# A change to a kernel

A Trainium2 kernel in raw Bass. Each change is traced through the code before it is run; then its result is given, and at the end why.

## The inputs

From the reference program:

~~~python
kernel_name = 'mk_prb_d1_jaxref_r8_2254c7'
~~~

The reference program's inputs, by name, type and shape:

~~~text
L0_attn_x: float32 [2, 1024, 512]
L0_attn_wq_a: float32 [192, 512]
L0_attn_q_norm_w: float32 [192]
L0_attn_wq_b: float32 [6144, 192]
L0_attn_wkv_a: float32 [128, 512]
L0_attn_kv_norm_w: float32 [64]
L0_attn_wkv_b: float32 [8192, 64]
L0_attn_wo: float32 [512, 4096]
L0_ffn_w12: float32 [1024, 512]
L0_ffn_b12: float32 [1024]
L0_ffn_w3: float32 [512, 512]
L0_ffn_b3: float32 [512]
~~~

## The kernel

This version passes the check below. Parts that the changes do not touch are left out, as marked.

~~~python
import numpy as np
from contextlib import ExitStack
import concourse.bass as bass
from concourse import mybir
from concourse.alu_op_type import AluOpType as ALU
ACT = mybir.ActivationFunctionType
AX = mybir.AxisListType
F32 = mybir.dt.float32
F32R = mybir.dt.float32r
F16 = mybir.dt.float16
BF16 = mybir.dt.bfloat16
P = 128
B, S, H = 2, 1024, 512
NH, NOPE, ROPE, VD = 32, 128, 64, 128
QL, KVL = 192, 64
FF = 512
TOK = B * S
NT = TOK // P
ST = S // P
KH = H // P
LAT = QL + KVL + ROPE
PAIRS = NH // 2
SCALE = 1.0 / float(np.sqrt(np.float32(NOPE + ROPE)))
LN_EPS, RMS_EPS = 1e-5, 1e-6
LAT_SPAN, ROPE_SPAN, LEN_EPS = 8.0, 256.0, 1e-30
O_SPAN, W_SPAN = 4096.0, 32768.0
X_SPAN, H_SPAN = 1024.0, 32768.0
ds = bass.ds
def dense(nc, io, scr, res):
    lat_hi, lat_lo, key_hi, key_lo, ch, cl, q_scale = (
        res[n] for n in ("lat_hi", "lat_lo", "key_hi", "key_lo", "ch", "cl", "q_scale"))
    raw, wf, wh, wl, qf, rot, qh, ql, cosT, sinT, ident, ident_b, mask_b = (
        res[n] for n in ("raw", "wf", "wh", "wl", "qf", "rot", "qh", "ql", "cosT", "sinT", "ident", "ident_b", "mask_b"))
    w_in, absorb_mm, wlat_ready, wh_ready, wl_ready, proj_mm, proj_out, rot_in, rot_mul, rot_add, qh_ready, ql_ready = (
        res[n] for n in ("w_in", "absorb_mm", "wlat_ready", "wh_ready", "wl_ready", "proj_mm", "proj_out",
                         "rot_in", "rot_mul", "rot_add", "qh_ready", "ql_ready"))
    TC = 4
    NCH = NT // TC
    MT = FF // P
    PARTS = NT // 2
    SLOTS = 6 * NCH
    with ExitStack() as ctx:
        sb = lambda n, s, d: ctx.enter_context(nc.sbuf_tensor(n + "_sb", s, d))
        sem = lambda n: ctx.enter_context(nc.semaphore(n))
        turned = [ctx.enter_context(nc.psum_tensor(f"turned{i}", [P, 512], F32)) for i in range(2)]
        sums = [ctx.enter_context(nc.psum_tensor(f"latent{i}", [P, 512], F32)) for i in range(2)]
# ... lines 47 to 54 left out
        flat = lambda a, s: a.rearrange(s + " -> p (" + " ".join(s.split()[1:]) + ")")
# ... lines 56 to 60 left out
        ones, mask = sb("ones_a", [P, P], F32), sb("mask", [P, P], F32)
# ... lines 62 to 64 left out
        eps = sb("eps", [P, 3], F32)
# ... lines 66 to 75 left out
        both, reach, w3_sq, rho, kap, b2s = (sb(n, [P, MT], F32) for n in ("both", "reach", "w3_sq", "rho", "kap", "b2s"))
# ... lines 77 to 93 left out
        sq_ready, len_ready, inv_ready, scl_ready = (sem(n) for n in ("sq_ready", "len_ready", "inv_ready", "scl_ready"))
# ... lines 95 to 101 left out
        up_mm, gate_ready, hf_ready, hh_ready, hl_ready, down_mm, y_in, y_ready, y_out = (
            sem(n) for n in ("up_mm", "gate_ready", "hf_ready", "hh_ready", "hl_ready", "down_mm", "y_in", "y_ready", "y_out"))
        block = ctx.enter_context(nc.Block())
        half = ROPE // 2
        TURN_AT = {2: 2, 4: 3, 6: 4, 8: 5, 10: 6, 12: 7}
        LATENT_AT = {2 * i + 1: i for i in range(PARTS)}
        BACK_AT = {2 * i + 2: i for i in range(PARTS)}
# ... lines 109 to 118 left out
        def _(sp):
            def load_x(n):
                sp.dma_start(x[:, n % 2], io["x"][:, TC * n:TC * (n + 1), :]).then_inc(x_in[n % 2], 16)
            def load_stage(i, src, to):
                n = src.shape[1] * src.shape[2]
                sp.dma_start(stage[i][:, 0:n].rearrange("p (k c) -> p k c", k=src.shape[1]), src).then_inc(to, 16)
            def load_y(n):
                for t in range(TC):
                    sp.dma_start(y[:, t, :], io["x"][:, TC * n + t, :]).then_inc(y_in, 16)
            load_x(0)
            load_stage(2, io["w12"][:, 0:2, :], stage_in[2])
            load_stage(3, io["w12"][:, 2:4, :], stage_in[3])
            sp.dma_start(ident[:], io["ident"]).then_inc(ident_in, 16)
            sp.dma_start(b12[:], io["b12"]).then_inc(b_in, 16)
            sp.dma_start(wlat[:], io["w_lat"]).then_inc(lat_in, 16)
            sp.wait_ge(c_set, 1)
            for dst, src in ((cos[:], io["cos_tok"]), (sin[:], io["sin_tok"]), (wcol[0:KVL, 0:1], io["kvw"]),
                             (wcol[ROPE:P, 1:2], io["kvw"]), (wcol[:, 2:3], io["qnw0"]), (wcol[:, 3:4], io["qnw1"])):
                sp.dma_start(dst, src).then_inc(c_in, 16)
            load_stage(0, io["w_rope"], rope_in)
            load_stage(1, io["w3"], w3_in)
            load_x(1)
            sp.dma_start(raw[0][:].rearrange("p h c -> p (h c)"), io["wqk"][:, 0, :]).then_inc(w_in[0], 16)
            sp.dma_start(wf[0][:, :, KVL:KVL + 2 * ROPE], io["wqp"][:, 0, :, :]).then_inc(w_in[0], 16)
            sp.wait_ge(xt_mm, TC)
            load_x(2)
            for dst, src in ((sinT, "sinT"), (cosT, "cosT"), (mask, "mask")):
                sp.dma_start(dst[:], io[src]).then_inc(t_in, 16)
            sp.wait_ge(w3l_ready, MT)
            load_y(0)
            sp.wait_ge(xt_mm, 2 * TC)
            load_x(3)
            for n in range(NCH):
                for t in range(TC):
                    sp.wait_ge(y_ready, TC * n + t + 1)
                    sp.dma_start(scr["y"][:, TC * n + t, :], y[:, t, :]).then_inc(y_out, 16)
                if n + 1 < NCH:
                    sp.wait_ge(y_out, 16 * TC * (n + 1))
                    load_y(n + 1)
            sp.wait_ge(y_out, 16 * NT)
# ... lines 159 to 513 left out
        def _(pe):
# ... lines 515 to 553 left out
            def up(g):
# ... lines 555 to 564 left out
                for at_first, (part, k) in enumerate(order):
# ... lines 566 to 569 left out
                    hi, lo = xh[:, n % 2, k, :], xl[:, n % 2, k, :]
                    nc.tensor.matmul(out, w12h[:, k, at], hi, start=(k == 0), stop=False)
                    nc.tensor.matmul(out, w12h[:, k, at], lo, start=False, stop=False)
                    mm = nc.tensor.matmul(out, w12l[:, k, at], hi, start=False, stop=(k == KH - 1))
                mm.then_inc(up_mm, 1)
            def down(t):
# ... lines 576 to 582 left out
                for m in range(MT):
                    nc.tensor.matmul(out, hh[:, m, rows], w3h[:, m, :], start=(m == 0), stop=False)
                    nc.tensor.matmul(out, hh[:, m, rows], w3l[:, m, :], start=False, stop=False)
                    mm = nc.tensor.matmul(out, hl[:, m, rows], w3h[:, m, :], start=False, stop=(m == MT - 1))
# ... lines 587 to 592 left out
            for m in range(2 * MT):
                for k in range(KH):
                    mm = nc.tensor.matmul(sums[0][:, m:m + 1], squares[:, k, m * P:(m + 1) * P], one_b[:, 0:1], start=(k == 0), stop=(k == KH - 1))
# ... lines 596 to 598 left out
            for s in range(SLOTS):
# ... lines 600 to 625 left out
                if s == 3:
                    pe.wait_ge(w_in[0], 32)
                    pe.wait_ge(xl_ready, TC + 2)
                    for t in range(2):
                        for h in range(2):
                            at = slice(t * P + h * KVL, t * P + (h + 1) * KVL)
                            mm = nc.tensor.matmul(turned[0][:, at], raw[0][:, h, t * P:(t + 1) * P], raw[0][:, h, 2 * P:],
                                                  start=True, stop=True)
                    mm.then_inc(absorb_mm, 1)
                if s in PROJECT_AT:
# ... lines 636 to 640 left out
                    pe.wait_ge(xl_ready, min(s + 3, NT))
# ... lines 642 to 644 left out
def attention(nc, io, scr, res):
    lat_hi, lat_lo, key_hi, key_lo, ch, cl, q_scale, wo_out = (
        res[n] for n in ("lat_hi", "lat_lo", "key_hi", "key_lo", "ch", "cl", "q_scale", "wo_out"))
    qf, rot, qh, ql, cosT, sinT, ident, ident_b, mask_b = (
        res[n] for n in ("qf", "rot", "qh", "ql", "cosT", "sinT", "ident", "ident_b", "mask_b"))
    w_in, absorb_mm, wlat_ready, wh_ready, wl_ready, proj_mm, proj_out, rot_in, rot_mul, rot_add, qh_ready, ql_ready = (
        res[n] for n in ("w_in", "absorb_mm", "wlat_ready", "wh_ready", "wl_ready", "proj_mm", "proj_out",
                         "rot_in", "rot_mul", "rot_add", "qh_ready", "ql_ready"))
    BLK = 4
    WINS = B * PAIRS
# ... lines 655 to 660 stand in the diff
    with ExitStack() as ctx:
        sb = lambda n, s, d: ctx.enter_context(nc.sbuf_tensor(n + "_sb", s, d))
        sem = lambda n: ctx.enter_context(nc.semaphore(n))
        score_long = ctx.enter_context(nc.psum_tensor("score_long", [P, 4, 512], F32))
        score_short = ctx.enter_context(nc.psum_tensor("score_short", [P, 512], F32))
        flip = ctx.enter_context(nc.psum_tensor("flip", [P, 512], F32))
        acc = ctx.enter_context(nc.psum_tensor("acc", [P, 512], F32))
        proj = ctx.enter_context(nc.psum_tensor("proj", [P, 512], F32))
        absorbed, of_out = proj[:, 0:2 * P], proj[:, 2 * P:]
        raw = [res["raw"][0], sb("wqk1", [P, 2, 2 * P + KVL], F32)]
        wf = [res["wf"][0], sb("wq_f1", [P, 2, 2 * P], F32)]
        wh = [res["wh"][0], sb("wq_h1", [P, 2, 2 * P], F32R)]
        wl = [res["wl"][0], sb("wq_l1", [P, 2, 2 * P], F32R)]
        prob = [sb("prob_short", [P, 2, 512], F32), sb("prob_long", [P, 2, S], F32)]
        prob_hl = sb("prob_hl", [P, NHL, 2 * S], F16)
        prob_t = sb("prob_t", [P, NPT, 2 * ST, P], F16)
        pth, ptl = sb("pth_short", [P, NPS, 512], F16), sb("ptl_short", [P, NPS, 512], F16)
# ... lines 678 to 683 stand in the diff
            sem(n) for n in ("hi_ready", "lo_ready", "pv_mm", "rtot_ready", "o_ready"))
        flip_mm, pth_ready, ptl_ready = sem("flip_mm"), sem("pth_ready"), sem("ptl_ready")
        turn_in = [sem(f"turn_in{i}") for i in range(NPT)]
        o_out = [sem("o_out0"), sem("o_out1")]
        block = ctx.enter_context(nc.Block())
        def tile(s, kind):
            return ST - 1 - s % BLK if kind == LONG else s % BLK
        def score_of(s, kind):
            buffer = score_long[:, 2 * (s % 2):2 * (s % 2) + 2, :].rearrange("p b c -> p (b c)") if kind == LONG else score_short[:]
            return buffer[:, 0:width(s, kind)]
        def width(s, kind):
            return (tile(s, kind) + 1) * P
        PIECE = {0: (1, 3), 2: (2, 0), 4: (2, 1), 6: (2, 2)}
# ... lines 697 to 703 stand in the diff
            return 4 * pair + place if ahead and pair < WINS else None
        def high_at(s):
            pair = s // WIN + 1
            return [4 * pair + n for n in (HIGH_FIRST if pair == 1 else HIGH).get(s % WIN, ())] if pair < WINS else []
# ... lines 708 to 718 stand in the diff
                j = p % 2
                sp.dma_start(raw[j][:].rearrange("p h c -> p (h c)"), io["wqk"][:, p, :]).then_inc(w_in[j], 16)
                sp.dma_start(wf[j][:, :, KVL:KVL + 2 * ROPE], io["wqp"][:, p, :, :]).then_inc(w_in[j], 16)
            def load_wo(pair):
                heads = slice(2 * pair, 2 * pair + 2)
                sp.dma_start(wv[:], io["wv"][:, heads, :]).then_inc(wo_in, 16)
                sp.dma_start(wo[:], io["wo"][:, heads, :]).then_inc(wo_in, 16)
            def turn(s):
                sp.wait_ge(lo_ready, s + 1)
                if s >= NPT:
                    sp.wait_ge(pv_mm, s - NPT + 1)
                n = 2 * width(s, LONG)
                sp.dma_start_transpose(prob_t[:, s % NPT, 0:n // P, :], prob_hl[:, s % NHL, 0:n]).then_inc(turn_in[s % NPT], 16)
            def store(w):
                sp.wait_ge(o_ready, BLK * (w + 1))
                sp.dma_start(scr["o"][w // 2, w % 2], o[:, w % 2].rearrange("p t c -> p (t c)")).then_inc(o_out[w % 2], 16)
            load_w(1)
            sp.dma_start(kvw2[:], io["kvw2"]).then_inc(kvw2_in, 16)
            load_wo(0)
            load_w(2)
            for s in range(STEPS):
                w, u = s // WIN, s % WIN
                turn(s)
                if u == 4 and w % 2 == 1 and w + 1 < WINS:
                    sp.wait_ge(vo_mm, w + 1)
                    load_wo((w + 1) // 2)
                p = new_pair(w)
                if u == (7 if w else 3) and p is not None and p + 2 < PAIRS:
                    sp.wait_ge(wl_ready, p + 1)
# ... lines 748 to 756 stand in the diff
                j = p % 2
                pe.wait_ge(w_in[j], 32 * (p // 2 + 1))
                for t in range(2):
                    for h in range(2):
                        at = slice(t * P + h * KVL, t * P + (h + 1) * KVL)
                        mm = nc.tensor.matmul(absorbed[:, at], raw[j][:, h, t * P:(t + 1) * P], raw[j][:, h, 2 * P:],
                                              start=True, stop=True)
                mm.then_inc(absorb_mm, 1)
            def output_weights(w):
                pe.wait_ge(wo_in, 32 * (w // 2 + 1))
                for h in range(2):
                    mm = nc.tensor.matmul(of_out[h * KVL:(h + 1) * KVL, :], wv[:, h, :],
                                          wo[:, h, w % 2 * H // 2:(w % 2 + 1) * H // 2], start=True, stop=True)
                mm.then_inc(vo_mm, 1)
            def project(n):
# ... lines 772 to 776 left out
                for i, (w, t, q, kind) in enumerate(terms):
                    mm = nc.tensor.matmul(proj[:], w[j][:, t, cols], q[:, kind, at], start=(i == 0), stop=(i == 4))
                mm.then_inc(proj_mm, 1)
            def scores(s, kind):
                pair, head, i = s // WIN, s % WIN // BLK, tile(s, kind)
# ... lines 782 to 792 left out
                mm = nc.tensor.matmul(out[:, w - P:w], ident_b[:], mask_b[:], start=False, stop=True)
                mm.then_inc(score_mm[kind], 1)
            def transposes(s):
# ... lines 796 to 798 left out
                for j in range(tile(s, SHORT) + 1):
                    at = slice(j * P, (j + 1) * P)
                    mm = nc.tensor.transpose(flip[:, at], prob[SHORT][:, s % 2, at], ident[:])
                mm.then_inc(flip_mm, 1)
            def values(s):
                b = s // WIN % 2
                for kind in (SHORT, LONG):
                    if kind == LONG:
                        pe.wait_ge(turn_in[s % NPT], turned(s))
# ... lines 808 to 812 left out
                    for j in range(i + 1):
                        if kind == LONG:
                            hi, lo = prob_t[:, s % NPT, j, :], prob_t[:, s % NPT, i + 1 + j, :]
                        else:
                            hi, lo = pth[:, s % NPS, j * P:(j + 1) * P], ptl[:, s % NPS, j * P:(j + 1) * P]
                        high, low = ch[:, b * ST + j, 0:KVL + 1], cl[:, b * ST + j, :]
                        nc.tensor.matmul(acc[:, at:at + KVL + 1], hi, high, start=(j == 0), stop=False)
# ... lines 820 to 827 stand in the diff
                    if s >= 2:
                        pe.wait_ge(exp_ready[LONG], s - 1)
                    scores(s, LONG)
                    if s >= 1:
                        pe.wait_ge(exp_ready[SHORT], s)
                    scores(s, SHORT)
                if 1 <= s <= STEPS:
# ... lines 835 to 839 left out
                    values(t)
                if s in proj_steps:
                    n = piece_at(s)
                    if s != proj_steps[0]:
                        pe.wait_ge(*proj_read_out(proj_steps[proj_steps.index(s) - 1]))
                    if n is not None:
                        if n % 4 == 0:
# ... lines 847 to 855 stand in the diff
                act.wait_ge(shift_ready[kind], s + 1)
                if s >= 2:
                    act.wait_ge(lo_ready if kind == LONG else flip_mm, s - 1)
                nc.scalar.activation(prob[kind][:, s % 2, 0:width(s, kind)], score_of(s, kind), ACT.Exp,
                                     bias=shift[:, s % (2 * WIN), kind:kind + 1], scale=-1.0).then_inc(exp_ready[kind], 1)
            def high_long(s):
                if s >= NHL:
                    act.wait_ge(turn_in[(s - NHL) % NPT], turned(s - NHL))
                act.wait_ge(exp_ready[LONG], s + 1)
                n = width(s, LONG)
                nc.scalar.activation(prob_hl[:, s % NHL, 0:n], prob[LONG][:, s % 2, 0:n], ACT.Copy).then_inc(hi_ready, 1)
            def high_short(s):
                if s >= NPS:
                    act.wait_ge(pv_mm, s - NPS + 1)
                act.wait_ge(flip_mm, s + 1)
                n = width(s, SHORT)
                nc.scalar.activation(pth[:, s % NPS, 0:n], flip[:, 0:n], ACT.Copy).then_inc(pth_ready, 1)
            def query_high(n):
                p, c, h = n // 4, n // 2 % 2, n % 2
                act.wait_ge(rot_add, n + 1)
                nc.scalar.activation(qh[:, 2 * (p % 2) + h, c * 512:(c + 1) * 512], qf[:, c, h, :], ACT.Copy).then_inc(qh_ready, 1)
            def take(n):
                act.wait_ge(ql_ready, n - 3)
                act.wait_ge(proj_mm, n + 1)
                nc.scalar.activation(qf[:, n // 2 % 2, n % 2, :], proj[:], ACT.Copy,
                                     scale=q_scale[:, n % 2:n % 2 + 1]).then_inc(proj_out, 1)
            def weights_latent(p):
                act.wait_ge(absorb_mm, p + 1)
                nc.scalar.activation(wf[p % 2][:].rearrange("p t (a c) -> p t a c", c=KVL)[:, :, slice(0, 4, 3), :],
                                     absorbed.rearrange("p (t h c) -> p t h c", t=2, h=2), ACT.Copy).then_inc(wlat_ready, 1)
# ... lines 886 to 891 stand in the diff
                if s >= 1:
                    high_short(s - 1)
                exp(s, LONG)
                exp(s, SHORT)
                high_long(s)
                n = piece_at(s)
                if n is not None:
                    take(n)
# ... lines 900 to 913 stand in the diff
                c = k % 2
                pool.wait_ge(proj_out, 2 * k + 2)
                half = ROPE // 2
                for h, base in ((0, KVL), (1, 0)):
                    for to, of in ((base, base + half), (base + half, base)):
                        pool.dma_start(rot[to:to + half, c, :], qf[of:of + half, c, h, :]).then_inc(rot_in[c], 16)
            def query_low(k):
                p, c = k // 2, k % 2
                at = slice(c * 512, (c + 1) * 512)
                for h in range(2):
                    pool.wait_ge(qh_ready, 2 * k + h + 1)
                    nc.gpsimd.tensor_tensor(ql[:, 2 * (p % 2) + h, at], qf[:, c, h, :], qh[:, 2 * (p % 2) + h, at],
                                            ALU.subtract).then_inc(ql_ready, 1)
            for k in range(2, 2 * WINS):
                c = k % 2
                at = slice(c * 512, (c + 1) * 512)
                swap_halves(k)
                pool.wait_ge(rot_add, 2 * k)
                if k > 2:
                    query_low(k - 1)
                pool.wait_ge(rot_in[c], 64 * (k // 2 + 1))
                nc.gpsimd.tensor_tensor(rot[:, c, :], rot[:, c, :], sinT[:, at], ALU.mult).then_inc(rot_mul, 1)
                pool.wait_ge(rot_mul, 2 * k + 1)
                for h, rows in ((0, slice(KVL, P)), (1, slice(0, ROPE))):
                    op = nc.gpsimd.tensor_tensor(qf[rows, c, h, :], qf[rows, c, h, :], cosT[rows, at], ALU.mult)
                op.then_inc(rot_mul, 1)
                pool.wait_ge(rot_mul, 2 * k + 2)
                for h, rows in ((0, slice(KVL, P)), (1, slice(0, ROPE))):
# ... lines 942 to 947 stand in the diff
                dve.wait_ge(score_mm[kind], s + 1)
                nc.vector.tensor_reduce(shift[:, s % (2 * WIN), kind:kind + 1], score_of(s, kind), AX.X,
                                        ALU.min).then_inc(shift_ready[kind], 1)
            def low_long(s):
                dve.wait_ge(hi_ready, s + 1)
                n = width(s, LONG)
                nc.vector.tensor_tensor(prob_hl[:, s % NHL, n:2 * n], prob[LONG][:, s % 2, 0:n], prob_hl[:, s % NHL, 0:n],
                                        ALU.subtract).then_inc(lo_ready, 1)
            def low_short(s):
                dve.wait_ge(pth_ready, s + 1)
                n = width(s, SHORT)
                nc.vector.tensor_tensor(ptl[:, s % NPS, 0:n], flip[:, 0:n], pth[:, s % NPS, 0:n],
                                        ALU.subtract).then_inc(ptl_ready, 1)
            def weights_low(p):
                dve.wait_ge(wh_ready, p + 1)
                nc.vector.tensor_tensor(wl[p % 2][:], wf[p % 2][:], wh[p % 2][:].bitcast(F32),
                                        ALU.subtract).then_inc(wl_ready, 1)
            def outputs(s):
                w, u = s // WIN, s % WIN
                h = u // BLK
                slots = acc[:, 0:4 * SLOT].rearrange("p (a b c) -> p a b c", a=2, b=2)
                dve.wait_ge(pv_mm, s + 1)
                nc.vector.reciprocal(rtot[:], slots[:, :, :, KVL]).then_inc(rtot_ready, 1)
                if u == 1 and w >= 2:
                    dve.wait_ge(o_out[w % 2], 16 * (w // 2))
                dve.wait_ge(rtot_ready, s // 2 + 1)
                two = slice(0, 4, 3) if u % BLK < 2 else slice(1, 3)
# ... lines 975 to 980 stand in the diff
                    least(s, LONG)
                    least(s, SHORT)
                t = s - LAG
                if t >= 0 and t % 2 == 1:
                    outputs(t)
                if 1 <= s <= STEPS:
                    low_short(s - 1)
# ... lines 988 to 1123 stand in the diff
    with ExitStack() as ctx:
# ... lines 1125 to 1135 stand in the diff
                res[n] = [sb(f"{n}0", s, d)]
# ... lines 1137 to 1146 stand in the diff
    freqs = np.float32(1.0) / (10000.0 ** expo).astype(np.float32)
    ang = np.outer(np.arange(S, dtype=np.float32), freqs).astype(np.float32)
    cos, sin = np.cos(ang).astype(np.float32), np.sin(ang).astype(np.float32)
    cosT = np.concatenate([cos.T, cos.T])
    rot = np.concatenate([-sin.T, sin.T])
    tok = lambda a: np.ascontiguousarray(a.reshape(ST, P, half).transpose(1, 0, 2))
    future = np.arange(P)[None, :] > np.arange(P)[:, None]
# ... lines 1154 to 1160 left out
def _layout(x):
    a = {k: np.asarray(v) for k, v in x.items()}
    half = ROPE // 2
# ... lines 1164 to 1192 left out
def kernel(**inputs):
# ... lines 1194 to 1197 left out
    io = {k: nc.dram_tensor(k, v.shape, mybir.dt.from_np(v.dtype), kind="ExternalInput").ap()
          for k, v in arrays.items()}
    io["out"] = nc.dram_tensor("out", (P, NT, H), F32, kind="ExternalOutput").ap()
# ... lines 1201 to 1203 left out
~~~

## The check

Each version is built for the chip and then run in the instruction-level simulator with its race detector on. The run must end, and the outputs must be finite and agree with the reference within bounds. A version can fail by a data race, a semaphore race, a deadlock, NaN or inf, wrong values, a read of memory that it has not written, or a refusal by the build. The simulator fills memory that was never written with NaN and refuses most reads of bytes that still belong to an earlier tile. The race detector takes semaphore waits and drains, with what follows from them, as order. Queue order serves between TensorE's matmuls and transposes, except in the row-tile case below; on another engine it does not order a compute instruction's write after an earlier compute instruction's read, whatever the distance. It also counts as data races, when nothing orders them, two engines on one PSUM bank and 32-partition quadrant, reads included; two matmuls from different row tiles of one tiling mode into one bank and quadrant; and two Pool instructions in which different Q7 cores both read or both write the same 16 partitions, the cores being counted from each operand's start partition. A wait on an engine's compute instruction covers its earlier compute instructions. Most reads of SBUF or PSUM bytes last written under another tensor's name are refused, padding included.

## Change 1, to the kernel above

~~~diff
--- before.py
+++ after.py
@@ -655,6 +655,10 @@
     WIN = ST
     STEPS = WINS * WIN
     LAG = 5
+    CHUNKS, CP, G = 4, PAIRS // 4, 2
+    PG = PAIRS // G
+    UNITS = G * (NT - 1)
+    POOL_PAIRS = 8
     NHL, NPT, NPS = 4, 4, 5
     SLOT = KVL + 2
     SHORT, LONG = 0, 1
@@ -678,6 +682,30 @@
         shift, rtot = sb("shift", [P, 2 * WIN, 2], F32), sb("rtot", [P, 2, 2], F32)
         o = sb("o", [P, 2, ST, P], F32)
         wv, wo, kvw2 = sb("wv", [P, 2, KVL], F32), sb("wo", [P, 2, H], F32), sb("kvw2", [P, 1], F32)
+        wo_sq, junk = sb("wo_sq", [P, WINS], F32), sb("junk3", [P, H // 2], BF16)
+        sq, size, scale, inverse = (sb(n, [P, 1], F32) for n in ("sq", "size", "scale", "inverse"))
+        ones, eps = sb("ones", [P, P], F32), sb("eps3", [P, 1], F32)
+        flat = lambda a, s: a.rearrange(s + " -> p (" + " ".join(s.split()[1:]) + ")")
+        first_hi = sb("first_hi", [P, PAIRS, P], F16)
+        first_lo = flat(rot[:], "p c t").bitcast(F16).rearrange("p (q c) -> p q c", c=P)
+        woh, wol = (nc.alloc_sbuf_tensor_at(n, [P, PAIRS, H], F16, offset=res["lat_at"] + i * PAIRS * H * 2)
+                    for i, n in enumerate(("woh_sb", "wol_sb")))
+        even_o, odd_o = qf[:].rearrange("p c h t -> p c (h t)"), [
+            flat(a[:, 0:2, :], "p r t").bitcast(F32) for a in (qh, ql)]
+        y = [flat(a[:], "p t c") for a in wf]
+        b3 = flat(raw[1][:], "p h c")[:, 0:H]
+        sums = [score_long[:, 0, :], score_long[:, 1, :]]
+        norm, back = proj[:, 0:1], proj[:]
+        sq_ready, norm_mm, size_ready, scale_ready, set_ready = (
+            sem(n) for n in ("osq_ready", "norm_mm", "size_ready", "scale_ready", "set_ready"))
+        woh_ready, wol_ready, pool_scaled, pool_woh, pool_wol = (
+            sem(n) for n in ("woh_ready", "wol_ready", "pool_scaled", "pool_woh", "pool_wol"))
+        first_in, second_in, last_in, back_mm, bh_ready, bl_ready = (
+            sem(n) for n in ("first_in", "second_in", "last_in", "back_mm", "bh_ready", "bl_ready"))
+        tile_in = [[sem(f"tile_in{j}{g}") for g in range(G)] for j in range(2)]
+        sum_in, b3_in, y_init = [sem("sum_in0"), sem("sum_in1")], sem("b3_in"), sem("y_init")
+        oh_ready, ol_ready, sum_mm, y_ready, stored = (
+            sem(n) for n in ("oh_ready", "ol_ready", "sum_mm", "sum_ready", "out_stored"))
         kvw2_in, wo_in, vo_mm, wo_ready = sem("kvw2_in"), sem("wo_in"), sem("vo_mm"), sem("wo_ready")
         score_mm, shift_ready, exp_ready = ([sem(n + "_short"), sem(n + "_long")] for n in ("score", "shift", "exp"))
         hi_ready, lo_ready, pv_mm, rtot_ready, o_ready = (
@@ -697,7 +725,10 @@
         PIECE_FIRST = {0: (1, 2), 1: (1, 3), 4: (2, 0), 5: (2, 1), 7: (2, 2)}
         HIGH = {1: (0, 1), 5: (2, 3)}
         HIGH_FIRST = {3: (0, 1), 6: (2, 3)}
-        absorb_at, high_weights_at = lambda s: s % WIN == (2 if s < WIN else 3), lambda s: s % WIN == (3 if s < WIN else 5)
+        OUT_AT = {w * WIN + (3 if w else 2): w for w in range(WINS - 1)} | {(WINS - 2) * WIN + 5: WINS - 1}
+        absorb_at, high_weights_at = lambda s: s in OUT_AT, lambda s: s % WIN == (3 if s < WIN else 5)
+        SUM_AT, NORM_AT, SCALE_AT = STEPS - 10, STEPS - 9, STEPS - 8
+        BACK_AT = {STEPS - 5: 0, STEPS - 3: 1, STEPS - 1: 2, STEPS + 1: 3}
         def piece_at(s):
             ahead, place = (PIECE_FIRST if s < WIN else PIECE).get(s % WIN, (0, 0))
             pair = s // WIN + ahead
@@ -708,11 +739,17 @@
         proj_steps = [s for s in range(STEPS) if piece_at(s) is not None or absorb_at(s)]
         def proj_read_out(s):
             n = piece_at(s)
-            return (proj_out, n + 1) if n is not None else (wo_ready, s // WIN + 1)
+            return (proj_out, n + 1) if n is not None else (wo_ready, OUT_AT[s] + 1)
         def new_pair(w):
             p = 1 if w == 0 else (w + 3) // 2 if w % 2 == 1 else PAIRS
             return p if p < PAIRS else None
         turned = lambda s: 16 * (s // NPT + 1)
+        def unit_of(v):
+            return 1 + v // G, v % G
+        def o_of(t, g):
+            return even_o[:, g, :] if t % 2 == 0 else odd_o[g]
+        def o_in(t):
+            return 16 * (t // 2) if t % 2 == 0 else 32 + 16 * (t // 2)
         @block.sync
         def _(sp):
             def load_w(p):
@@ -748,9 +785,31 @@
                     load_w(p + 2)
                 if u == LAG and w >= 1:
                     store(w - 1)
-            store(WINS - 1)
-            for j in range(2):
-                sp.wait_ge(o_out[j], 16 * (WINS // 2))
+            def turn_unit(v):
+                tile_no, g = unit_of(v)
+                sp.wait_ge(ol_ready, v + 1)
+                if v < NPT:
+                    sp.wait_ge(pv_mm, STEPS + v - NPT + 1)
+                else:
+                    sp.wait_ge(sum_mm, tile_no - 1)
+                sp.dma_start_transpose(prob_t[:, v % NPT], prob_hl[:, v % NHL]).then_inc(turn_in[v % NPT], 16)
+            def load_tile(i):
+                b, at = i // ST, slice(i % ST * P, (i % ST + 1) * P)
+                if b == 1:
+                    sp.wait_ge(o_out[1], 16 * (WINS // 2))
+                for g in range(G):
+                    sp.dma_start(o_of(i, g).rearrange("p (q c) -> p q c", c=P),
+                                 scr["o"][g * PG:(g + 1) * PG, b, :, at].rearrange("q p c -> p q c")
+                                 ).then_inc(tile_in[i % 2][g], 16)
+            sp.wait_ge(back_mm, CHUNKS)
+            load_tile(2)
+            for i in range(1, NT):
+                for g in range(G):
+                    turn_unit(G * (i - 1) + g)
+                if i == 2:
+                    store(WINS - 1)
+                if i + 2 < NT:
+                    load_tile(i + 2)
         @block.tensor
         def _(pe):
             def absorb(p):
@@ -820,8 +879,56 @@
                         nc.tensor.matmul(acc[:, at:at + KVL], hi, low, start=False, stop=False)
                         mm = nc.tensor.matmul(acc[:, at:at + KVL + 1], lo, high, start=False, stop=(j == i))
                 mm.then_inc(pv_mm, 1)
+            def out_norm():
+                pe.wait_ge(set_ready, 2)
+                pe.wait_ge(sq_ready, 1)
+                pe.wait_ge(wo_ready, WINS)
+                nc.tensor.matmul(norm, ones[:], sq[:], start=True, stop=True).then_inc(norm_mm, 1)
+            def turn_back(c):
+                if c == 0:
+                    pe.wait_ge(size_ready, 1)
+                    pe.wait_ge(first_in, 16)
+                else:
+                    pe.wait_ge(bl_ready, c)
+                if c == CHUNKS // 2:
+                    pe.wait_ge(second_in, 16)
+                if c == CHUNKS - 1:
+                    pe.wait_ge(last_in, 16)
+                for k in range(CP):
+                    q = CP * c + k
+                    mm = nc.tensor.transpose(back[:, k * P:(k + 1) * P], o_of(0, q // PG)[:, q % PG * P:(q % PG + 1) * P], ident[:])
+                mm.then_inc(back_mm, 1)
+            def first_sums(c):
+                if c == 0:
+                    pe.wait_ge(exp_ready[LONG], STEPS - 1)
+                pe.wait_ge(bl_ready, c + 1)
+                for p in range(CP * c, CP * c + CP):
+                    if p < POOL_PAIRS:
+                        pe.wait_ge(pool_wol, p + 1)
+                    else:
+                        pe.wait_ge(wol_ready, p - POOL_PAIRS + 1)
+                    nc.tensor.matmul(sums[0], first_hi[:, p, :], woh[:, p, :], start=(p == 0), stop=False)
+                    nc.tensor.matmul(sums[0], first_hi[:, p, :], wol[:, p, :], start=False, stop=False)
+                    mm = nc.tensor.matmul(sums[0], first_lo[:, p, :], woh[:, p, :], start=False, stop=(p == PAIRS - 1))
+                if c == CHUNKS - 1:
+                    mm.then_inc(sum_mm, 1)
+            def tile_sums(i):
+                if i >= 2:
+                    pe.wait_ge(y_ready, i - 1)
+                for g in range(G):
+                    v = G * (i - 1) + g
+                    pe.wait_ge(turn_in[v % NPT], turned(STEPS + v))
+                    for k in range(PG):
+                        p = g * PG + k
+                        hi, lo = prob_t[:, v % NPT, k, :], prob_t[:, v % NPT, PG + k, :]
+                        nc.tensor.matmul(sums[i % 2], hi, woh[:, p, :], start=(p == 0), stop=False)
+                        nc.tensor.matmul(sums[i % 2], hi, wol[:, p, :], start=False, stop=False)
+                        mm = nc.tensor.matmul(sums[i % 2], lo, woh[:, p, :], start=False, stop=(p == PAIRS - 1))
+                mm.then_inc(sum_mm, 1)
             for s in range(STEPS + LAG):
                 w, u = s // WIN, s % WIN
+                if STEPS <= s < STEPS + CHUNKS:
+                    first_sums(s - STEPS)
                 if s < STEPS:
                     if u == 0 and w >= 1:
                         pe.wait_ge(ql_ready, 4 * (w + 1))
@@ -847,9 +954,15 @@
                             pe.wait_ge(wl_ready, n // 8 + 1)
                         project(n)
                     if absorb_at(s):
-                        if new_pair(w) is not None:
+                        if u < 5 and new_pair(w) is not None:
                             absorb(new_pair(w))
-                        output_weights(w)
+                        output_weights(OUT_AT[s])
+                if s == NORM_AT:
+                    out_norm()
+                if s in BACK_AT:
+                    turn_back(BACK_AT[s])
+            for i in range(1, NT):
+                tile_sums(i)
         @block.scalar
         def _(act):
             def exp(s, kind):
@@ -886,6 +999,17 @@
             def weights_high(p):
                 act.wait_ge(wlat_ready, p + 1)
                 nc.scalar.activation(wh[p % 2][:], wf[p % 2][:], ACT.Copy).then_inc(wh_ready, 1)
+            def back_high(c):
+                act.wait_ge(back_mm, c + 1)
+                nc.scalar.activation(flat(first_hi[:, CP * c:CP * c + CP, :], "p q c"), back, ACT.Copy,
+                                     scale=O_SPAN).then_inc(bh_ready, 1)
+            def out_high(p):
+                nc.scalar.activation(woh[:, p, :], wo_out[:, p, :], ACT.Copy, scale=inverse[:]).then_inc(woh_ready, 1)
+            def unit_high(v):
+                tile_no, g = unit_of(v)
+                act.wait_ge(tile_in[tile_no % 2][g], o_in(tile_no))
+                act.wait_ge(turn_in[v % NPT], turned(STEPS + v - NHL))
+                nc.scalar.activation(prob_hl[:, v % NHL, 0:PG * P], o_of(tile_no, g), ACT.Copy, scale=O_SPAN).then_inc(oh_ready, 1)
             act.wait_ge(kvw2_in, 16)
             for s in range(STEPS):
                 w, u = s // WIN, s % WIN
@@ -900,14 +1024,29 @@
                 for n in high_at(s):
                     query_high(n)
                 if absorb_at(s):
-                    act.wait_ge(vo_mm, w + 1)
-                    if new_pair(w) is not None:
+                    m = OUT_AT[s]
+                    act.wait_ge(vo_mm, m + 1)
+                    if u < 5 and new_pair(w) is not None:
                         weights_latent(new_pair(w))
-                    nc.scalar.activation(wo_out[:, w // 2, w % 2 * H // 2:(w % 2 + 1) * H // 2], of_out, ACT.Copy,
+                    nc.scalar.activation(junk[:], of_out, ACT.Square, scale=kvw2[:, 0:1], accum_out=wo_sq[:, m:m + 1])
+                    nc.scalar.activation(wo_out[:, m // 2, m % 2 * H // 2:(m % 2 + 1) * H // 2], of_out, ACT.Copy,
                                          scale=kvw2[:, 0:1]).then_inc(wo_ready, 1)
                 if high_weights_at(s) and new_pair(w) is not None:
                     weights_high(new_pair(w))
+                if s == NORM_AT:
+                    act.wait_ge(norm_mm, 1)
+                    nc.scalar.activation(size[:], norm, ACT.Sqrt, bias=eps[:], scale=1.0 / (W_SPAN * W_SPAN)).then_inc(size_ready, 1)
+                if s in BACK_AT:
+                    back_high(BACK_AT[s])
             high_short(STEPS - 1)
+            act.wait_ge(scale_ready, 2)
+            for p in range(POOL_PAIRS, 3 * PAIRS // 4):
+                out_high(p)
+            back_high(CHUNKS - 1)
+            for p in range(3 * PAIRS // 4, PAIRS):
+                out_high(p)
+            for v in range(UNITS):
+                unit_high(v)
         @block.gpsimd
         def _(pool):
             def swap_halves(k):
@@ -942,6 +1081,48 @@
                     nc.gpsimd.tensor_tensor(qf[rows, c, h, :], qf[rows, c, h, :], rot[rows, c, :],
                                             ALU.add).then_inc(rot_add, 1)
             query_low(2 * WINS - 1)
+            nc.gpsimd.memset(ones[:], 1.0).then_inc(set_ready, 1)
+            def load_first(i, g, lo, hi, to):
+                pool.dma_start(o_of(i, g).rearrange("p (q c) -> p q c", c=P)[:, lo - g * PG:hi - g * PG, :],
+                               scr["o"][lo:hi, 0, :, i * P:(i + 1) * P].rearrange("q p c -> p q c")).then_inc(to, 16)
+            def load_y(i):
+                pool.dma_start(y[i % 2], scr["y"][:, i, :]).then_inc(sum_in[i % 2], 16)
+            def add_bias(i):
+                pool.wait_ge(sum_in[i % 2], 16 * (i // 2 + 1))
+                nc.gpsimd.tensor_tensor(y[i % 2], y[i % 2], b3, ALU.add).then_inc(y_init, 1)
+            def out_pair(p):
+                nc.gpsimd.tensor_scalar(wo_out[:, p, :], wo_out[:, p, :], inverse[:], None, ALU.mult).then_inc(pool_scaled, 1)
+                pool.wait_ge(pool_scaled, p + 1)
+                nc.gpsimd.tensor_copy(woh[:, p, :], wo_out[:, p, :]).then_inc(pool_woh, 1)
+                pool.wait_ge(pool_woh, p + 1)
+                nc.gpsimd.tensor_tensor(wol[:, p, :], wo_out[:, p, :], woh[:, p, :], ALU.subtract).then_inc(pool_wol, 1)
+            pool.wait_ge(ql_ready, 4 * WINS)
+            pool.wait_ge(o_out[0], 16 * (WINS // 2 - 1))
+            load_first(0, 0, 0, PG, first_in)
+            load_first(0, 1, PG, PAIRS - 1, second_in)
+            load_y(0)
+            load_y(1)
+            pool.dma_start(b3, io["b3"].broadcast_to([P, H])).then_inc(b3_in, 16)
+            pool.wait_ge(wo_ready, WINS)
+            pool.wait_ge(scale_ready, 2)
+            for p in range(POOL_PAIRS):
+                if p == 5:
+                    pool.wait_ge(o_out[0], 16 * (WINS // 2))
+                    load_first(0, 1, PAIRS - 1, PAIRS, last_in)
+                    pool.wait_ge(score_mm[SHORT], STEPS - WIN)
+                    load_first(1, 0, 0, PG, tile_in[1][0])
+                    load_first(1, 1, PG, PAIRS, tile_in[1][1])
+                out_pair(p)
+            pool.wait_ge(b3_in, 16)
+            add_bias(0)
+            add_bias(1)
+            for i in range(NT):
+                pool.wait_ge(y_ready, i + 1)
+                pool.dma_start(io["out"][:, i, :], y[i % 2]).then_inc(stored, 16)
+                pool.wait_ge(stored, 16 * (i + 1))
+                if i + 2 < NT:
+                    load_y(i + 2)
+                    add_bias(i + 2)
         @block.vector
         def _(dve):
             def least(s, kind):
@@ -975,6 +1156,28 @@
                 nc.vector.tensor_tensor(
                     o[:, w % 2, :, h * KVL:(h + 1) * KVL].rearrange("p (a b) c -> p a b c", b=2)[:, two],
                     slots[:, :, :, 0:KVL], rtot[:].unsqueeze(3).broadcast_to([P, 2, 2, KVL]), ALU.mult).then_inc(o_ready, 1)
+            def back_low(c):
+                dve.wait_ge(bh_ready, c + 1)
+                at = slice(CP * c, CP * c + CP)
+                nc.vector.scalar_tensor_tensor(out=flat(first_lo[:, at, :], "p q c"), in0=back, scalar=O_SPAN,
+                                               in1=flat(first_hi[:, at, :], "p q c"), op0=ALU.mult,
+                                               op1=ALU.subtract).then_inc(bl_ready, 1)
+            def out_low(p):
+                dve.wait_ge(woh_ready, p - POOL_PAIRS + 1)
+                nc.vector.scalar_tensor_tensor(out=wol[:, p, :], in0=wo_out[:, p, :], scalar=inverse[:], in1=woh[:, p, :],
+                                               op0=ALU.mult, op1=ALU.subtract).then_inc(wol_ready, 1)
+            def unit_low(v):
+                tile_no, g = unit_of(v)
+                dve.wait_ge(oh_ready, v + 1)
+                both = prob_hl[:, v % NHL, :]
+                nc.vector.scalar_tensor_tensor(out=both[:, PG * P:], in0=o_of(tile_no, g), scalar=O_SPAN,
+                                               in1=both[:, 0:PG * P], op0=ALU.mult, op1=ALU.subtract).then_inc(ol_ready, 1)
+            def finish(i):
+                dve.wait_ge(sum_mm, i + 1)
+                dve.wait_ge(y_init, i + 1)
+                nc.vector.scalar_tensor_tensor(out=y[i % 2], in0=sums[i % 2], scalar=scale[:], in1=y[i % 2],
+                                               op0=ALU.mult, op1=ALU.add).then_inc(y_ready, 1)
+            nc.vector.memset(eps[:], LEN_EPS).then_inc(set_ready, 1)
             for s in range(STEPS + LAG):
                 w, u = s // WIN, s % WIN
                 if s < STEPS:
@@ -988,136 +1191,28 @@
                     low_long(s - 1)
                 if s < STEPS and s > 0 and high_weights_at(s - 1) and new_pair(w) is not None:
                     weights_low(new_pair(w))
-def combine(nc, io, scr, wo_out):
-    NR = NT // 2
-    G = 2
-    PG = PAIRS // G
-    with ExitStack() as ctx:
-        sb = lambda n, s, d: ctx.enter_context(nc.sbuf_tensor(n + "_sb", s, d))
-        sem = lambda n: ctx.enter_context(nc.semaphore(n))
-        acc = [ctx.enter_context(nc.psum_tensor(f"sum{i}", [P, 512], F32)) for i in range(2)]
-        norm = ctx.enter_context(nc.psum_tensor("norm", [P, 512], F32))
-        woh, wol = sb("woh", [P, PAIRS, H], F16), sb("wol", [P, PAIRS, H], F16)
-        ones, eps = sb("ones", [P, P], F32), sb("eps3", [P, 1], F32)
-        junk = sb("junk3", [P, PAIRS, H], BF16)
-        sq, size, scale, inverse = sb("sq", [P, 1], F32), sb("size", [P, 1], F32), sb("scale", [P, 1], F32), sb("inverse", [P, 1], F32)
-        o = sb("o_nat", [P, 2, G, PG * P], F32)
-        o_hl = sb("o_hl", [P, 2, G, 2 * PG * P], F16)
-        oT = sb("oT", [P, 2, G, 2 * PG, P], F16)
-        y, b3 = sb("y_in", [P, 2, H], F32), sb("b3", [P, H], F32)
-        woh_ready, wol_ready = sem("woh_ready"), sem("wol_ready")
-        in_t = [[sem(f"tile_in{j}{g}") for g in range(G)] for j in range(2)]
-        turn_in = [[sem(f"tile_turn{j}{g}") for g in range(G)] for j in range(2)]
-        in_y, b3_in, y_init = [sem("sum_in0"), sem("sum_in1")], sem("b3_in"), sem("y_init")
-        set_ready, sq_ready, norm_mm, size_ready, scale_ready = (
-            sem(n) for n in ("set_ready", "osq_ready", "norm_mm", "size_ready", "scale_ready"))
-        oh_ready, ol_ready, sum_mm, y_ready, stored = (
-            sem(n) for n in ("oh_ready", "ol_ready", "sum_mm", "sum_ready", "out_stored"))
-        block = ctx.enter_context(nc.Block())
-        loads = lambda t: 16 * (t // 2 + 1)
-        @block.sync
-        def _(sp):
-            def load(t):
-                b, i = t // ST, t % ST
-                for g in range(G):
-                    sp.dma_start(o[:, t % 2, g, :].rearrange("p (q c) -> p q c", c=P),
-                                 scr["o"][g * PG:(g + 1) * PG, b, :, i * P:(i + 1) * P].rearrange("q p c -> p q c")
-                                 ).then_inc(in_t[t % 2][g], 16)
-            load(0)
-            load(1)
-            for t in range(NT):
-                for g in range(G):
-                    sp.wait_ge(ol_ready, G * t + g + 1)
-                    if t >= 2:
-                        sp.wait_ge(sum_mm, t - 1)
-                    sp.dma_start_transpose(oT[:, t % 2, g], o_hl[:, t % 2, g]).then_inc(turn_in[t % 2][g], 16)
-                if t + 2 < NT:
-                    load(t + 2)
-        @block.gpsimd
-        def _(pool):
-            def load(t):
-                pool.dma_start(y[:, t % 2, :], scr["y"][:, t, :]).then_inc(in_y[t % 2], 16)
-            nc.gpsimd.memset(ones[:], 1.0).then_inc(set_ready, 1)
-            def add_bias(t):
-                pool.wait_ge(in_y[t % 2], loads(t))
-                nc.gpsimd.tensor_tensor(y[:, t % 2, :], y[:, t % 2, :], b3[:], ALU.add).then_inc(y_init, 1)
-            pool.dma_start(b3[:], io["b3"].broadcast_to([P, H])).then_inc(b3_in, 16)
-            load(0)
-            load(1)
-            pool.wait_ge(b3_in, 16)
-            add_bias(0)
-            add_bias(1)
-            for t in range(NT):
-                pool.wait_ge(y_ready, t + 1)
-                pool.dma_start(io["out"][:, t, :], y[:, t % 2, :]).then_inc(stored, 16)
-                pool.wait_ge(stored, 16 * (t + 1))
-                if t + 2 < NT:
-                    load(t + 2)
-                    add_bias(t + 2)
-        @block.tensor
-        def _(pe):
-            pe.wait_ge(set_ready, 2)
-            pe.wait_ge(sq_ready, 1)
-            nc.tensor.matmul(norm[:, 0:1], ones[:], sq[:], start=True, stop=True).then_inc(norm_mm, 1)
-            for t in range(NT):
-                j = t % 2
-                if t >= 2:
-                    pe.wait_ge(y_ready, t - 1)
-                for pair in range(PAIRS):
-                    g, k = pair // PG, pair % PG
-                    if k == 0:
-                        pe.wait_ge(turn_in[j][g], loads(t))
-                    if t == 0:
-                        pe.wait_ge(wol_ready, pair + 1)
-                    hi, lo = oT[:, j, g, k, :], oT[:, j, g, PG + k, :]
-                    nc.tensor.matmul(acc[j][:], hi, woh[:, pair, :], start=(pair == 0), stop=False)
-                    nc.tensor.matmul(acc[j][:], hi, wol[:, pair, :], start=False, stop=False)
-                    mm = nc.tensor.matmul(acc[j][:], lo, woh[:, pair, :], start=False, stop=(pair == PAIRS - 1))
-                mm.then_inc(sum_mm, 1)
-        @block.scalar
-        def _(act):
-            def high(t):
-                for g in range(G):
-                    act.wait_ge(in_t[t % 2][g], loads(t))
-                    if t >= 2:
-                        act.wait_ge(turn_in[t % 2][g], loads(t - 2))
-                    nc.scalar.activation(o_hl[:, t % 2, g, 0:PG * P], o[:, t % 2, g, :], ACT.Copy,
-                                         scale=O_SPAN).then_inc(oh_ready, 1)
-            nc.scalar.activation(junk[:], wo_out[:], ACT.Square, accum_out=sq[:]).then_inc(sq_ready, 1)
-            high(0)
-            act.wait_ge(set_ready, 2)
-            act.wait_ge(norm_mm, 1)
-            nc.scalar.activation(size[:], norm[:, 0:1], ACT.Sqrt, bias=eps[:], scale=1.0 / (W_SPAN * W_SPAN)).then_inc(size_ready, 1)
-            act.wait_ge(scale_ready, 1)
-            for p in range(PAIRS):
-                nc.scalar.activation(woh[:, p, :], wo_out[:, p, :], ACT.Copy, scale=inverse[:]).then_inc(woh_ready, 1)
-            for t in range(1, NT):
-                high(t)
-        @block.vector
-        def _(dve):
-            def low(t):
-                for g in range(G):
-                    dve.wait_ge(oh_ready, G * t + g + 1)
-                    half = o_hl[:, t % 2, g, :]
-                    nc.vector.scalar_tensor_tensor(out=half[:, PG * P:], in0=o[:, t % 2, g, :], scalar=O_SPAN,
-                                                   in1=half[:, 0:PG * P], op0=ALU.mult, op1=ALU.subtract).then_inc(ol_ready, 1)
-            nc.vector.memset(eps[:], LEN_EPS).then_inc(set_ready, 1)
-            low(0)
-            dve.wait_ge(size_ready, 1)
-            nc.vector.reciprocal(inverse[:], size[:]).then_inc(scale_ready, 1)
-            nc.vector.tensor_scalar(scale[:], size[:], 1.0 / O_SPAN, None, ALU.mult).then_inc(scale_ready, 1)
-            for p in range(PAIRS):
-                dve.wait_ge(woh_ready, p + 1)
-                nc.vector.scalar_tensor_tensor(out=wol[:, p, :], in0=wo_out[:, p, :], scalar=inverse[:], in1=woh[:, p, :],
-                                               op0=ALU.mult, op1=ALU.subtract).then_inc(wol_ready, 1)
-            for t in range(NT):
-                if t + 1 < NT:
-                    low(t + 1)
-                dve.wait_ge(sum_mm, t + 1)
-                dve.wait_ge(y_init, t + 1)
-                dve.wait_ge(scale_ready, 2)
-                nc.vector.scalar_tensor_tensor(out=y[:, t % 2, :], in0=acc[t % 2][:], scalar=scale[:], in1=y[:, t % 2, :],
-                                               op0=ALU.mult, op1=ALU.add).then_inc(y_ready, 1)
+                if s == SUM_AT:
+                    dve.wait_ge(wo_ready, WINS)
+                    nc.vector.tensor_reduce(sq[:], wo_sq[:], AX.X, ALU.add).then_inc(sq_ready, 1)
+                if s == SCALE_AT:
+                    dve.wait_ge(size_ready, 1)
+                    nc.vector.reciprocal(inverse[:], size[:]).then_inc(scale_ready, 1)
+                    nc.vector.tensor_scalar(scale[:], size[:], 1.0 / O_SPAN, None, ALU.mult).then_inc(scale_ready, 1)
+                if s - 1 in BACK_AT:
+                    back_low(BACK_AT[s - 1])
+                if s == STEPS:
+                    for p in range(POOL_PAIRS, 3 * PAIRS // 4):
+                        out_low(p)
+                if s == STEPS + 2:
+                    for p in range(3 * PAIRS // 4, PAIRS):
+                        out_low(p)
+                    for v in range(G):
+                        unit_low(v)
+            for i in range(NT):
+                if 0 < i < NT - 1:
+                    for g in range(G):
+                        unit_low(G * i + g)
+                finish(i)
 def build(nc, io):
     scr = {n: nc.dram_tensor("kept_" + n, s, F32, kind="Internal").ap() for n, s in (
         ("y", (P, NT, H)), ("o", (PAIRS, B, P, ST * P)))}
@@ -1125,11 +1220,12 @@
         with ExitStack() as inner:
             sb = lambda n, s, d: inner.enter_context(nc.sbuf_tensor(n + "_res", s, d))
             sem = lambda n: inner.enter_context(nc.semaphore(n))
+            lat_at = -(-nc.sbuf_base // 32) * 32
             res = {n: sb(n, s, d) for n, s, d in (
-                ("lat_hi", [P, 2, TOK], F32R), ("lat_lo", [P, 1, TOK], F32R), ("key_hi", [P, 2, TOK], F16),
-                ("key_lo", [P, 2, TOK], F16), ("ch", [P, NT, KVL + 2], F16), ("cl", [P, NT, KVL], F16), ("q_scale", [P, 2], F32),
+                ("lat_hi", [P, 2, TOK], F32R), ("lat_lo", [P, 1, TOK], F32R), ("cosT", [P, S], F32), ("sinT", [P, S], F32),
+                ("key_hi", [P, 2, TOK], F16), ("key_lo", [P, 2, TOK], F16), ("ch", [P, NT, KVL + 2], F16), ("cl", [P, NT, KVL], F16), ("q_scale", [P, 2], F32),
                 ("qf", [P, 2, 2, 512], F32), ("rot", [P, 2, 512], F32), ("qh", [P, 4, S], F16), ("ql", [P, 4, S], F16),
-                ("cosT", [P, S], F32), ("sinT", [P, S], F32), ("ident", [P, P], F32),
+                ("ident", [P, P], F32),
                 ("ident_b", [P, P], BF16), ("mask_b", [P, P], BF16))}
             for n, s, d in (("raw", [P, 2, 2 * P + KVL], F32), ("wf", [P, 2, 2 * P], F32),
                             ("wh", [P, 2, 2 * P], F32R), ("wl", [P, 2, 2 * P], F32R)):
@@ -1137,10 +1233,10 @@
             res |= {n: sem(n) for n in ("absorb_mm", "wlat_ready", "wh_ready", "wl_ready", "proj_mm", "proj_out",
                                         "rot_mul", "rot_add", "qh_ready", "ql_ready")}
             res |= {n: [sem(f"{n}{j}") for j in range(2)] for n in ("w_in", "rot_in")}
+            res["lat_at"] = lat_at
             dense(nc, io, scr, res)
             res["wo_out"] = ctx.enter_context(nc.sbuf_tensor("wo_out", [P, PAIRS, H], F32, side="right"))
             attention(nc, io, scr, res)
-        combine(nc, io, scr, res["wo_out"])
 def _tables():
     half = ROPE // 2
     expo = (np.arange(0, ROPE, 2, dtype=np.float32) / np.float32(ROPE)).astype(np.float64)
~~~

### Trace

1. Hunks in order.
   - 655: new constants. WINS=32, WIN=8, STEPS=256, G=2, PG=8, UNITS=30, CHUNKS=4, CP=4, POOL_PAIRS=8.
   - 678: `combine`'s buffers move into `attention`. woh/wol sit at `lat_at`, first_lo over rot, even_o over qf, odd_o over qh/ql, y over wf, b3 over raw[1], sums over score_long, norm/back over proj. New semaphores are added.
   - 697, 708: OUT_AT, SUM_AT=246, NORM_AT=247, SCALE_AT=248, BACK_AT={251:0, 253:1, 255:2, 257:3}, and unit_of, o_of, o_in.
   - 748: SP tail (turn_unit, load_tile).
   - 820, 847: PE out_norm, turn_back, first_sums, tile_sums.
   - 886, 900: ACT back_high, out_high, unit_high, per-window Square.
   - 942: Pool tail (load_first, load_y, out_pair, stores).
   - 975, 988: DVE back_low, out_low, unit_low, finish. `combine` is removed.
   - 1125: cosT and sinT move to just after lat_lo, and `lat_at` is recorded.

2. Bytes under woh/wol. Each is 16·512·2 = 16384 bytes per partition. lat_hi is 2·2048·4 = 16384, lat_lo 8192, cosT 4096 and sinT 4096, together 32768. The overlay therefore ends exactly where sinT ends. Is lat_hi still read when woh is written? The last `project` is n=127 at s=240 (PIECE[0]=(1,3), w=30). woh writes wait on `scale_ready` 2, which follows `size_ready`, then `norm_mm`, a matmul at s=247 on the same PE queue. The Trainium skill's TensorE page says matmuls complete in program order, so the project reads are over. cosT/sinT are last read by Pool at k=63. ACT's `query_high(127)` at s=245 waits `rot_add` 128, and ACT's later woh writes precede DVE's wol writes at p≥8. Pool's own wol writes for p<8 cover only lat_lo. Closed.

3. Output weights. OUT_AT maps 2→0, 11→1, …, 243→30, 245→31. At s=245, `output_weights(31)` waits wo_in 32·16 = 512. load_wo(15) is issued at w=29, u=4 after vo_mm 30 (PE s=235), so the count arrives. ACT waits vo_mm 32 and squares of_out into `wo_sq[:, 31:32]`; every column 0..31 is written once. The PE proj guard uses `(wo_ready, OUT_AT[s] + 1)`, which is 31 before the write at 245, and out_norm waits wo_ready 32. Each ACT copy follows its Square on one queue, so wo_ready covers both PSUM reads. Closed.

4. Norm chain. DVE s=246 waits wo_ready 32 (ACT s=245) and raises sq_ready. PE s=247 waits set_ready 2, meaning DVE's memset and Pool's memset of ones, and sq_ready 1. Pool's memset follows `query_low(63)`, which needs qh_ready 128 from ACT s=245. ACT s=247 waits norm_mm, and DVE s=248 waits size_ready. Each wait looks to an earlier step of another engine, so no cycle forms here.

5. Tile 0. Pool waits ql_ready 128 and o_out[0] ≥ 240, then fills qf with pairs 0..14. Could store(30) help fill the 240? store(30) needs o_ready 124, and window 30's `outputs` waits o_out[0] ≥ 240 first (`w >= 2`, 16·15). So that store starts only after 240. Pair 15 is loaded at p==5 after o_out[0] 256, from store(30) at SP s=253. turn_back(0) at s=251 waits size_ready and first_in, the later chunks wait bl_ready, and chunk 3 waits last_in. ACT and DVE use the proj bank in turn through back_mm, bh_ready and bl_ready. rot under first_lo is finished because ACT saw rot_add 128 before bh_ready. Closed.

6. first_sums at s=256..259. sums[0] is bank 0 of score_long, last used by step 254; `exp_ready[LONG]` ≥ 255 covers it. Pairs 0..7 need pool_wol 1..8; Pool's p==5 waits are store(30) and score_mm[SHORT] ≥ 248, neither depending on PE past 255. Pairs 8..11 need DVE's out_low at s=256, fed by ACT after its loop. back_high(3) needs back_mm 4 from PE s=257. No cycle here.

7. Tile 1 overlay. odd_o[0] is qh rows 0:2 and odd_o[1] is ql rows 0:2, 2048 F16 each, or 1024 F32 = PG·P. Those rows serve even windows, window 30 last, whose scores end at s=247. score_mm[SHORT] ≥ 248 covers that. Pool then issues `load_first(1, 0, 0, PG, tile_in[1][0])` and `load_first(1, 1, PG, PAIRS, tile_in[1][1])`. Each is one `dma_start` with `.then_inc(to, 16)`, so each semaphore reaches 16.

8. Who waits on tile_in? ACT in `unit_high(v)`: `act.wait_ge(tile_in[tile_no % 2][g], o_in(tile_no))`. For v=0, `unit_of(0)` gives tile 1, g=0. `o_in(1)` takes the odd branch, `32 + 16 * (t // 2)` = 32 + 0 = 32. Is there another increment of tile_in[1][0] to bring 16 up to 32? The even branch gives o_in(2) = 16, one load, which matches load_tile(2) as the first load into tile_in[0]. For tile 3 the odd branch gives 48.

9. Every writer of tile_in[1][*]: Pool's two load_first calls (once, at p==5) and SP's `load_tile(i)` for odd i. The other load_first calls raise first_in, second_in and last_in. The first odd load_tile is load_tile(3), issued at the end of the SP trip i=1. Before it, `turn_unit(0)` waits `ol_ready` ≥ 1. That comes only from DVE `unit_low(0)`, which waits `oh_ready` ≥ 1, which comes only from ACT `unit_high(0)`, the instruction waiting for 32. The ring is ACT → SP load_tile(3) → ol_ready → DVE → oh_ready → ACT. tile_in[1][0] stays at 16.

10. Could the 16 be doubled? The Trainium skill's DMA page says all participating engines together bring the semaphore to the full 16 for an increment of 16. load_first(1, 0, ...) has the same shape as load_tile, for which even tiles count 16. So 32 is never met. The other wait in unit_high(0), turn_in[0] ≥ 16·(252//4+1) = 1024, is met by the 64 turns s=0,4,…,252; it is not the blocker.

11. Consequences. DVE stands in s=258 at unit_low(0), before outputs(255) and all `finish` calls. y_ready never rises, so Pool waits at `y_ready` 1 and nothing is stored. SP stands at ol_ready 1.

12. Remaining places. y over wf and b3 over raw[1] are loaded after ql_ready 128, long after the last pair's weights were consumed. The SP load_tile for batch 1 waits o_out[1] 256, from store(31) issued at i=2. In turn_unit, v=4 (tile 3) waits sum_mm 2, meaning tiles 0 and 1, and v//4 reuse fits. No earlier race is visible in the printed lines.

13. Weighing. The fault certain on every schedule is the count 32 in `o_in(1)` against a single load of 16, with the next increment behind the same wait. The accesses before it (overlays, proj bank, tile 0) are ordered by printed waits. The forecast is a run that stops with ACT, DVE, SP and Pool waiting.

Verdict before the run: it deadlocks (chance of passing: 4 in 100).

### Result

The version deadlocked.

~~~text
DeadlockException: Deadlock detected!
simulate(): machine quiescent with 44 timeline(s) still parked — deadlock:
  core 0 I-16360: parked on SemWait { wait: SyncWait { sync_type: semaphore, id: 237, ant_name: Some("turn_in0"), wait_mode: sem_ge_imm, wait_value: Some(1040), wait_reg: None }, receive_overhead_ns: 29 }
  core 0 I-16
~~~

## Trying a fix

Steps 8 to 10 found it: `o_in(1)` asks 32 where one load gives 16. The message, cut after its first entry, shows turn_in0 awaiting 1040 = 16·(256//4 + 1), unit 0's turn, stuck behind that wait. Correcting `o_in` mends every odd tile.

~~~diff
--- before.py
+++ after.py
@@ -750,5 +750,5 @@
             return even_o[:, g, :] if t % 2 == 0 else odd_o[g]
         def o_in(t):
-            return 16 * (t // 2) if t % 2 == 0 else 32 + 16 * (t // 2)
+            return 16 * ((t + 1) // 2)
         @block.sync
         def _(sp):
~~~

Tiles 1 and 2 now wait for 16, tiles 3 and 4 for 32, one load each per semaphore, so the ring opens. Each later load is issued after `ol_ready` has covered the previous readers, so no count arrives early. The risk is a race in the tail that the deadlock hid; the printed waits on `sum_mm`, `turn_in`, `y_ready` and `o_out` order its reuse, which makes a pass likely. Chance of passing: 88 in 100.

The patched version stopped with an error in the simulator.

~~~text
RuntimeError: Attempt to update semaphore #208 tile_in10 but it's being used by a software dma
~~~

### A second try, on top of the first

The first fault is gone: the simulator now refuses an update of `tile_in10` that the deadlock kept from being reached. Pool's `load_first(1, 0, 0, PG, tile_in[1][0])` raises it from a software DMA. SP's `load_tile(3)`, behind `ol_ready` 2, then raises the same semaphore from its own queue, and the message says that it is in use by a software DMA. `tile_in[1][1]` mixes the two in the same way; `first_in`, `second_in`, `last_in`, `sum_in`, `b3_in` and `stored` are raised by Pool alone, `tile_in[0]` by SP alone. A repair has to give tile 1 semaphores that only Pool raises. The early load stays on Pool, and `unit_high` waits for 16 on the new pair. `tile_in[1]` then begins with tile 3, so every later tile counts `16 * (t // 2)`.

~~~diff
--- before.py
+++ after.py
@@ -704,4 +704,5 @@
             sem(n) for n in ("first_in", "second_in", "last_in", "back_mm", "bh_ready", "bl_ready"))
         tile_in = [[sem(f"tile_in{j}{g}") for g in range(G)] for j in range(2)]
+        early_in = [sem(f"early_in{g}") for g in range(G)]
         sum_in, b3_in, y_init = [sem("sum_in0"), sem("sum_in1")], sem("b3_in"), sem("y_init")
         oh_ready, ol_ready, sum_mm, y_ready, stored = (
@@ -750,5 +751,5 @@
             return even_o[:, g, :] if t % 2 == 0 else odd_o[g]
         def o_in(t):
-            return 16 * ((t + 1) // 2)
+            return 16 * (t // 2)
         @block.sync
         def _(sp):
@@ -1008,5 +1009,8 @@
             def unit_high(v):
                 tile_no, g = unit_of(v)
-                act.wait_ge(tile_in[tile_no % 2][g], o_in(tile_no))
+                if tile_no == 1:
+                    act.wait_ge(early_in[g], 16)
+                else:
+                    act.wait_ge(tile_in[tile_no % 2][g], o_in(tile_no))
                 act.wait_ge(turn_in[v % NPT], turned(STEPS + v - NHL))
                 nc.scalar.activation(prob_hl[:, v % NHL, 0:PG * P], o_of(tile_no, g), ACT.Copy, scale=O_SPAN).then_inc(oh_ready, 1)
@@ -1111,6 +1115,6 @@
                     load_first(0, 1, PAIRS - 1, PAIRS, last_in)
                     pool.wait_ge(score_mm[SHORT], STEPS - WIN)
-                    load_first(1, 0, 0, PG, tile_in[1][0])
-                    load_first(1, 1, PG, PAIRS, tile_in[1][1])
+                    load_first(1, 0, 0, PG, early_in[0])
+                    load_first(1, 1, PG, PAIRS, early_in[1])
                 out_pair(p)
             pool.wait_ge(b3_in, 16)
~~~

Each semaphore is now raised from one kind of queue. Tile 1 waits for 16 on `early_in`; tiles 2 and 3 for 16 and tiles 4 and 5 for 32 on `tile_in`, matching one SP load each. The new risk is two more semaphores: `turn_in0` has number 237 and a few follow it, so 256 should suffice. A race in the later tiles, not yet reached, remains possible, but the printed waits order them. Chance of passing: 87 in 100.

The patched version passed the check.

The patch cures both faults in the simulator; the patched version was not run on a chip. Pool's early load of tile 1 stays, at the price of two semaphores, and no overlap is given up. The first try's "Correcting `o_in` mends every odd tile" is false: it mended their counts, but the first odd tile that SP loads still raised a semaphore of Pool's software DMA. The second try's "A repair has to give tile 1 semaphores that only Pool raises" is too strict: loading tile 1 from SP would also keep the two kinds apart, but it would give up Pool's early load.

## Why change 1 failed

A wait may count only loads whose issue does not depend on that wait; `load_tile(3)`, which the 32 needed, was issued behind it. The second rule is the simulator's: a semaphore used by a software DMA takes no update from SP's queue. Before the change SP issued every tile load in `combine`, so `loads(t)`, 16 per load, met both rules. Whether a chip would mind the shared semaphore, these runs do not show. On the count of 32 a chip would hang too: by the Trainium skill's DMA page, one load's engines bring 16, never 32.

The trace in hindsight. The forecast was right, by the real cause; steps 8 to 10 decided it. Step 9 names both writers of `tile_in[1][*]`, Pool and SP, but does not ask whether two kinds of DMA may share one semaphore. That second fault lay behind the deadlock, and step 12 does not reach it.

Step 4's "earlier step" is loose: ACT's wait for `norm_mm` at s=247 looks to PE's own s=247, which does not wait for that ACT step, so there is still no cycle. Steps 11 and 13 leave PE out of their lists of waiters; the printed wait is likely PE's in `tile_sums(1)`, one stage after the ring.

In step 8, tile 3 would have asked for 48 against 32, had the first wait been passed.

The pass of the patched version bears out the overlays of step 2, the norm chain of step 4 and the tile 0 order of step 5 in the simulator only.

To carry over. When the first loads of a double-buffered stream move to another engine, count each semaphore's increments up to every wait, first odd and even tile included, and check that the missing increment is not issued behind that same wait. Give the loads of a software DMA semaphores of their own.
